# A change to a kernel

A Trainium2 kernel in raw Bass for eight cores. Each change is traced through the code before it is run; then its result is given, and at the end why.

## The inputs

From the reference program:

~~~python
kernel_name = 'mk_seq_postln_d1_jaxref_1024_1702a1'
def setup_inputs(seed: int = 0):
    np.random.seed(seed)
    _w = jnp.asarray
    def _L0_attn_setup():
        import jax, jax.numpy as jnp
        import numpy as np
        NUM_HEADS = 16
        key = jax.random.key(seed)
        ks = jax.random.split(key, 5)
        B, L, D = (2, 2048, 1024)
        x = jax.random.normal(ks[0], (B, L, D), dtype=jnp.float32)
        s = 1.0 / np.sqrt(D)
        Wqkv_w = jax.random.normal(ks[1], (3 * D, D), dtype=jnp.float32) * s
        Wqkv_b = jax.random.normal(ks[2], (3 * D,), dtype=jnp.float32) * 0.01
        out_w = jax.random.normal(ks[3], (D, D), dtype=jnp.float32) * s
        out_b = jax.random.normal(ks[4], (D,), dtype=jnp.float32) * 0.01
        return {'x': x, 'Wqkv_w': Wqkv_w, 'Wqkv_b': Wqkv_b, 'out_w': out_w, 'out_b': out_b}
    _L0_attn_in = _L0_attn_setup()
    def _L0_ffn_setup():
        import jax, jax.numpy as jnp
        import numpy as np
        DIM = 1024
        HIDDEN = 3072
        SCALE = 1.0 / 127.0
        def _dequant(w_int, dtype):
            return w_int.astype(dtype) * jnp.asarray(SCALE, dtype)
        key = jax.random.key(seed)
        k_x, k_g, k_u, k_d = jax.random.split(key, 4)
        x = jax.random.normal(k_x, (4, 2048, DIM), dtype=jnp.float32)
        w_gate = jax.random.randint(k_g, (HIDDEN, DIM), -127, 128, dtype=jnp.int32)
        w_up = jax.random.randint(k_u, (HIDDEN, DIM), -127, 128, dtype=jnp.int32)
        w_down = jax.random.randint(k_d, (DIM, HIDDEN), -127, 128, dtype=jnp.int32)
        return {'x': x, 'w_gate': w_gate, 'w_up': w_up, 'w_down': w_down}
    _L0_ffn_in = _L0_ffn_setup()
    _d = {
        "L0_attn_x": _L0_attn_in["x"],
        "L0_attn_Wqkv_w": _L0_attn_in["Wqkv_w"],
        "L0_attn_Wqkv_b": _L0_attn_in["Wqkv_b"],
        "L0_attn_out_w": _L0_attn_in["out_w"],
        "L0_attn_out_b": _L0_attn_in["out_b"],
        "L0_ffn_w_gate": _L0_ffn_in["w_gate"],
        "L0_ffn_w_up": _L0_ffn_in["w_up"],
        "L0_ffn_w_down": _L0_ffn_in["w_down"],
    }
    _x0 = _d["L0_attn_x"]
    _d["L0_attn_x"] = jax.random.normal(jax.random.fold_in(jax.random.key(seed), 1), (16, 2048, 1024), dtype=_x0.dtype)
    del _x0
    return _d
~~~

## The kernel

This version passes the check below.

~~~python
import contextlib
import numpy as np
import concourse.bass as bass
import concourse.mybir as mybir
from concourse.bass_utils import run_bass_kernel_spmd
F32 = mybir.dt.float32
BF16 = mybir.dt.bfloat16
I32 = mybir.dt.int32
AF = mybir.ActivationFunctionType
ALU = mybir.AluOpType
P = 128
D = 1024
DC = D // P
H3 = 3072
H3C = H3 // P
HEADS = 16
L = 2048
SEQS = 2
CHUNKS = SEQS * L // P
TILES = CHUNKS // 4
SCALE_K = 0.125
SQ = 1.0 / 127.0
EPS = 1e-5
SC, YO, ST, TR = 2, 4, 6, 7
SEMAPHORES = (
    "const", "cols", "bias", "wo", "xf0", "xf1", "xr0", "xr1", "tm0", "tm1", "fm0", "fm1",
    "wqk0", "wqk1", "wqk2", "wqk3", "wqk4", "wqk5", "wqk6", "wqk7", "wv0", "wv1",
    "cv2", "cv3", "cv4", "cv5", "cvd",
    "pair0", "pair1", "pair2", "pair3", "pair4", "pair5",
    "wd0", "wd1", "wd2", "wd3", "wd4", "wd5", "wd6",
    "lf0", "lf1", "lt0", "lt1", "lt2", "lt3", "out0", "out1", "out2",
    "proj", "kev", "qev", "vev", "kscale", "sc", "mask", "y", "yev", "S", "Sev", "kT", "ktev",
    "op", "xob", "res", "sq", "mean", "var", "sqrt", "rstd", "ln", "x1T", "x1ev",
    "g", "u", "silu", "h", "dn",
)
def at_slot(h):
    return 8 * (h // 8) + 4 * (h % 2) + (h % 8) // 2
def s_evacs(G):
    return G - G // 16
def gu_bank(f, hc):
    if f == 0 and hc < 12:
        return 0
    return 4 * (f % 2) + 2 * (hc % 2)
def dn_bank(f, cc):
    side = f % 2 if cc >= 2 else 1 - f % 2
    return 4 * side + 2 * (cc % 2)
WD_LOADS = [(0, 4), (4, 8), (8, 12), (12, 16), (16, 19), (19, 21), (21, 24)]
WD_OF = [i for i, (a, b) in enumerate(WD_LOADS) for _ in range(a, b)]
def build_core_program():
    nc = bass.Bass("TRN2", target_bir_lowering=False, dynamic_dma_scratch_size=8192)
    x_h = nc.dram_tensor("x", [SEQS * L, D], F32, kind="ExternalInput").ap()
    xT_h = nc.dram_tensor("xT", [TILES, P, DC, 512], F32, kind="ExternalInput").ap()
    wqk_h = nc.dram_tensor("wqk", [8, P, DC * 256], F32, kind="ExternalInput").ap()
    wv_h = nc.dram_tensor("wv", [2, P, DC * 512], F32, kind="ExternalInput").ap()
    cols_h = nc.dram_tensor("cols", [P, 16], F32, kind="ExternalInput").ap()
    vb_h = nc.dram_tensor("vb", [1, D], F32, kind="ExternalInput").ap()
    wo_h = nc.dram_tensor("wo", [P, DC * D], F32, kind="ExternalInput").ap()
    ob_h = nc.dram_tensor("ob", [1, D], F32, kind="ExternalInput").ap()
    wgu_h = nc.dram_tensor("wgu", [6, P, 8192], I32, kind="ExternalInput").ap()
    wd_h = nc.dram_tensor("wd", [P, H3C * D], I32, kind="ExternalInput").ap()
    out_h = nc.dram_tensor("out", [SEQS * L, D], F32, kind="ExternalOutput").ap()
    wgu_scr = nc.dram_tensor("wgu_scr", [4, P, 8192], BF16, kind="Internal").ap()
    wd_scr = nc.dram_tensor("wd_scr", [P, H3C * D], BF16, kind="Internal").ap()
    x1t_scr = nc.dram_tensor("x1t_scr", [CHUNKS, P, D], BF16, kind="Internal").ap()
    x1f_scr = nc.dram_tensor("x1f_scr", [CHUNKS, P, D], BF16, kind="Internal").ap()
    probe = nc.alloc_sbuf_tensor("_base_probe", [P, 4], F32)
    top = [nc.lookup_mloc(probe).addr]
    def put(name, shape, dtype, offset):
        return nc.alloc_sbuf_tensor_at(name, shape, dtype, offset=offset)
    def at(name, shape, dtype):
        o = (top[0] + 63) // 64 * 64
        n = 1
        for s in shape[1:]:
            n *= s
        top[0] = o + n * mybir.dt.size(dtype)
        return put(name, shape, dtype, o), o
    wqk, base = at("wqk_bf", [P, 8, DC, 256], BF16)
    wv, _ = at("wv_bf", [P, 2, DC, 512], BF16)
    pairs = [None, None]
    pairs += [put("wgu%d" % j, [P, 2, DC, 512], BF16, base + 16384 * (j - 2)) for j in (2, 3, 4)]
    pairs[0], _ = at("wgu0", [P, 2, DC, 512], BF16)
    pairs[1], _ = at("wgu1", [P, 2, DC, 512], BF16)
    wo, base = at("wo_bf", [P, DC, D], BF16)
    pairs.append(put("wgu5", [P, 2, DC, 512], BF16, base))
    qk0, h_base = at("qk0", [P, 16, 512], BF16)
    v0, _ = at("v0", [P, 4, D], BF16)
    h_fm = put("h_fm", [P, H3C, 512], BF16, h_base)
    v1, wd_base = at("v1", [P, 4, D], BF16)
    qk1, _ = at("qk1", [P, 16, 512], BF16)
    at_sb, _ = at("at_sb", [P, 2, HEADS, P], BF16)
    k_tm, _ = at("k_tm", [P, 2, D], BF16)
    y_fm, _ = at("y_fm", [P, DC, P], BF16)
    x1f, _ = at("x1f", [P, 2, D], BF16)
    S_sb, _ = at("S_sb", [P, 512], BF16)
    vb_bc, _ = at("vb_bc", [P, D], BF16)
    ob_bc, _ = at("ob_bc", [P, D], BF16)
    top[0] = wd_base + H3C * D * 2
    wd = put("wd_bf", [P, H3C, D], BF16, wd_base)
    qk, v = (qk0, qk1), (v0, v1)
    x_fm, base = at("x_fm", [P, 2, DC, 512], BF16)
    x1_fm = put("x1_fm", [P, 2, 4, DC, P], BF16, base)
    h1f, _ = at("h1f", [P, 3, D], F32)
    xr, base = at("xr", [P, 2, D], F32)
    x1_in = put("x1_in", [P, 4, D], BF16, base)
    x1_tm, _ = at("x1_tm", [P, 2, D], BF16)
    silu_s, _ = at("silu_s", [P, 2, 512], BF16)
    sqs, _ = at("sqs", [P, D], BF16)
    ident, _ = at("ident", [P, P], BF16)
    mask, _ = at("mask", [P, P], BF16)
    cols, _ = at("cols_sb", [P, 16], F32)
    ones, _ = at("ones", [1, P], BF16)
    zeros, _ = at("zeros", [1, 512], BF16)
    eps, _ = at("eps", [P, 1], F32)
    stats, _ = at("stats", [P, 3, 8], F32)
    assert top[0] <= 229376, top[0]
    ps = nc.alloc_psum_tensor("ps", [P, 8, 512], F32)
    tr = ps[:, TR, :].bitcast(BF16)
    mask8 = mask[:].unsqueeze(1).to_broadcast([P, 8, P])
    def two(b):
        return ps[:, b:b + 2, :].rearrange("p a n -> p (a n)")
    with contextlib.ExitStack() as ctx:
        sem = {n: ctx.enter_context(nc.semaphore(n)) for n in SEMAPHORES}
        block = ctx.enter_context(nc.Block())
        @block.tensor
        def _(e):
            def projection(T, idx):
                b = idx % 2
                if idx == 0:
                    e.wait_ge(sem["xf%d" % (T % 2)], 16 * (T // 2 + 1))
                if T > 0 and idx < 2:
                    e.wait_ge(sem["vev"], 8 * T - 1 + idx)
                if idx < 16:
                    i = idx // 2
                    oc = i if b else 8 + i
                    if idx >= 2:
                        e.wait_ge(sem["qev" if b else "kev"], 8 * T + i)
                    if T == 0 and i % 2 == 0:
                        e.wait_ge(sem["wqk%d" % (oc // 2)], 16)
                    for kc in range(DC):
                        ins = e.matmul(ps[:, b, :], wqk[:, oc // 2, kc, (oc % 2) * P:(oc % 2 + 1) * P],
                                       x_fm[:, T % 2, kc, :], start=(kc == 0), stop=(kc == DC - 1))
                else:
                    s, n2 = (idx - 16) // 2, idx % 2
                    if idx < 18:
                        e.wait_ge(sem["qev" if b else "kev"], 8 * T + 8)
                        if T == 0:
                            e.wait_ge(sem["wv%d" % n2], 16)
                    else:
                        e.wait_ge(sem["vev"], 8 * T + idx - 17)
                    for kc in range(DC):
                        ins = e.matmul(ps[:, b, :], x_fm[:, T % 2, kc, s * P:(s + 1) * P],
                                       wv[:, n2, kc, :], start=(kc == 0), stop=(kc == DC - 1))
                ins.then_inc(sem["proj"], 1)
            def gate(f, hc):
                n = 24 * f + hc
                b = gu_bank(f, hc)
                if hc == 0:
                    e.wait_ge(sem["lf%d" % (f % 2)], 16 * (f // 2 + 1))
                if f == 0 and hc % 4 == 0:
                    e.wait_ge(sem["pair%d" % (hc // 4)], 16)
                if f == 0 and hc == 0:
                    e.wait_ge(sem["vev"], 8 * TILES - 1)
                elif f == 0 and hc <= 12:
                    e.wait_ge(sem["silu"], hc)
                elif f == 0 and hc == 13:
                    e.wait_ge(sem["mask"], 2 * CHUNKS)
                elif hc < 2:
                    e.wait_ge(sem["res"], CHUNKS + 4 * (f - 1) + hc + 1)
                else:
                    e.wait_ge(sem["silu"], n - 1)
                for kc in range(DC):
                    ins = e.matmul(ps[:, b, :], pairs[hc // 4][:, 0, kc, (hc % 4) * P:(hc % 4 + 1) * P],
                                   x1_fm[:, f % 2, :, kc, :], start=(kc == 0), stop=(kc == DC - 1))
                ins.then_inc(sem["g"], 1)
            def up(f, hc):
                n = 24 * f + hc
                b = gu_bank(f, hc) + 1
                if f == 0 and hc == 0:
                    e.wait_ge(sem["vev"], 8 * TILES)
                elif f == 0 and hc <= 12:
                    e.wait_ge(sem["h"], hc)
                elif hc >= 2 and not (f == 0 and hc == 13):
                    e.wait_ge(sem["h"], n - 1)
                for kc in range(DC):
                    ins = e.matmul(ps[:, b, :], pairs[hc // 4][:, 1, kc, (hc % 4) * P:(hc % 4 + 1) * P],
                                   x1_fm[:, f % 2, :, kc, :], start=(kc == 0), stop=(kc == DC - 1))
                ins.then_inc(sem["u"], 1)
            def fill(G, k):
                T, idx = G // 4, 6 * (G % 4) + k
                if T < TILES - 1:
                    projection(T + 1, idx)
                elif idx % 2 == 0:
                    gate(0, idx // 2)
                else:
                    up(0, idx // 2)
            def scores(G, half):
                T, c = G // 4, G % 4
                if c == 0 and half == 0:
                    e.wait_ge(sem["kev"], 8 * T + 8)
                    e.wait_ge(sem["qev"], 8 * T + 8)
                if 2 * G + half > 0:
                    e.wait_ge(sem["mask"], 2 * G + half)
                for h in range(8 * half, 8 * half + 8):
                    r0, q = 64 * (h % 2), (h % 8) // 2
                    ins = e.matmul(ps[:, SC + h % 2, q * P:(q + 1) * P],
                                   qk[T % 2][r0:r0 + 64, 8 + h // 2, c * P:(c + 1) * P],
                                   qk[T % 2][r0:r0 + 64, h // 2, c * P:(c + 1) * P],
                                   start=(q == 0), stop=(q == 3), skip_group_check=True)
                ins.then_inc(sem["sc"], 1)
            def attend(G):
                T, c, g = G // 4, G % 4, G % 16
                e.wait_ge(sem["mask"], 2 * G + 2)
                e.wait_ge(sem["vev"], 8 * T + 2 * c + 2)
                if G > 0:
                    e.wait_ge(sem["res"], G)
                for h in range(HEADS):
                    r0, pair = 64 * (h % 2), h // 2
                    ins = e.matmul(ps[r0:r0 + 64, YO + pair // 4, (pair % 4) * P:(pair % 4 + 1) * P],
                                   v[T % 2][:, c, h * 64:(h + 1) * 64], at_sb[:, G % 2, at_slot(h), :],
                                   start=(pair % 4 == 0), stop=(g == 0), skip_group_check=True)
                if g > 0:
                    e.wait_ge(sem["Sev"], s_evacs(G))
                    for h in range(HEADS):
                        r0, pair = 64 * (h % 2), h // 2
                        ins = e.matmul(ps[r0:r0 + 64, YO + pair // 4, (pair % 4) * P:(pair % 4 + 1) * P],
                                       S_sb[r0:r0 + 64, pair * 64:(pair + 1) * 64],
                                       qk[T % 2][r0:r0 + 64, pair, c * P:(c + 1) * P],
                                       start=False, stop=True, skip_group_check=True)
                ins.then_inc(sem["y"], 1)
            def update_state(G):
                T, c, g = G // 4, G % 4, G % 16
                if g == 15:
                    return
                e.wait_ge(sem["ktev"], G + 1)
                if g == 0:
                    if G > 0:
                        e.wait_ge(sem["Sev"], s_evacs(G - 1))
                    e.matmul(ps[:, ST, :], ones[0:1, :], zeros[0:1, :], start=True, stop=True,
                             skip_group_check=True)
                for h in range(HEADS):
                    r0, pair = 64 * (h % 2), h // 2
                    ins = e.matmul(ps[r0:r0 + 64, ST, pair * 64:(pair + 1) * 64],
                                   k_tm[:, G % 2, h * 64:(h + 1) * 64], v[T % 2][:, c, h * 64:(h + 1) * 64],
                                   start=False, stop=(g == 14), skip_group_check=True)
                ins.then_inc(sem["S"], 1)
            def out_projection(G):
                e.wait_ge(sem["yev"], G + 1)
                if G == 0:
                    e.wait_ge(sem["wo"], 16)
                for n2 in range(2):
                    for kc in range(DC):
                        ins = e.matmul(ps[:, YO + n2, :], y_fm[:, kc, :], wo[:, kc, n2 * 512:(n2 + 1) * 512],
                                       start=(kc == 0), stop=(kc == DC - 1))
                ins.then_inc(sem["op"], 1)
            def k_transposes(G):
                T, c = G // 4, G % 4
                if c == 0:
                    e.wait_ge(sem["kev"], 8 * T + 8)
                if G > 2:
                    e.wait_ge(sem["x1ev"], G - 2)
                for fc in range(DC):
                    ins = e.transpose(tr[:, fc * P:(fc + 1) * P], qk[T % 2][:, 8 + fc, c * P:(c + 1) * P], ident[:])
                ins.then_inc(sem["kT"], 1)
            def x1_transposes(G):
                e.wait_ge(sem["ln"], G + 1)
                e.wait_ge(sem["ktev"], min(G + 3, CHUNKS))
                if G > 0:
                    e.wait_ge(sem["x1ev"], G)
                for fc in range(DC):
                    ins = e.transpose(tr[:, fc * P:(fc + 1) * P], x1_tm[:, G % 2, fc * P:(fc + 1) * P], ident[:])
                ins.then_inc(sem["x1T"], 1)
            def down(f, cc):
                b = dn_bank(f, cc)
                n = CHUNKS + 4 * f + cc
                if cc >= 2:
                    e.wait_ge(sem["h"], 24 * f + 21 + cc)
                elif f > 0:
                    e.wait_ge(sem["res"], n - 1)
                elif cc == 0:
                    e.wait_ge(sem["res"], CHUNKS)
                else:
                    e.wait_ge(sem["x1ev"], CHUNKS)
                    e.wait_ge(sem["Sev"], s_evacs(CHUNKS - 1))
                for hc in range(H3C):
                    if cc == 0:
                        e.wait_ge(sem["h"], 24 * f + hc + 1)
                        if f == 0:
                            e.wait_ge(sem["wd%d" % WD_OF[hc]], 16)
                    for n2 in range(2):
                        ins = e.matmul(ps[:, b + n2, :], h_fm[:, hc, cc * P:(cc + 1) * P],
                                       wd[:, hc, n2 * 512:(n2 + 1) * 512],
                                       start=(hc == 0), stop=(hc == H3C - 1))
                ins.then_inc(sem["dn"], 1)
            e.wait_ge(sem["const"], 7)
            for idx in range(24):
                projection(0, idx)
                if idx == 18:
                    scores(0, 0)
                if idx == 20:
                    scores(0, 1)
                if idx == 22:
                    k_transposes(0)
            for G in range(CHUNKS):
                more = G + 1 < CHUNKS
                if more:
                    scores(G + 1, 0)
                fill(G, 0)
                attend(G)
                update_state(G)
                fill(G, 1)
                if more:
                    scores(G + 1, 1)
                fill(G, 2)
                out_projection(G)
                if more:
                    k_transposes(G + 1)
                fill(G, 3)
                if G > 0:
                    x1_transposes(G - 1)
                fill(G, 4)
                fill(G, 5)
            for hc in range(12, H3C):
                gate(0, hc)
                up(0, hc)
                if hc == 13:
                    x1_transposes(CHUNKS - 1)
            for f in range(TILES):
                for hc in range(H3C if f else 0):
                    gate(f, hc)
                    up(f, hc)
                for cc in range(4):
                    down(f, cc)
        @block.vector
        def _(e):
            def q_evacuation(T, i):
                e.wait_ge(sem["proj"], 24 * T + 2 * i + 2)
                e.tensor_scalar(qk[T % 2][:, i, :], ps[:, 1, :], 1.0, cols[:, i:i + 1],
                                ALU.mult, ALU.add).then_inc(sem["qev"], 1)
            def v_evacuation(T, j):
                e.wait_ge(sem["proj"], 24 * T + 16 + j + 1)
                s, n2 = j // 2, j % 2
                e.tensor_tensor(v[T % 2][:, s, n2 * 512:(n2 + 1) * 512], ps[:, n2, :],
                                vb_bc[:, n2 * 512:(n2 + 1) * 512], ALU.add).then_inc(sem["vev"], 1)
            def hidden(f, hc):
                n = 24 * f + hc
                e.wait_ge(sem["silu"], n + 1)
                e.wait_ge(sem["u"], n + 1)
                e.tensor_tensor(h_fm[:, hc, :], silu_s[:, n % 2, :], ps[:, gu_bank(f, hc) + 1, :],
                                ALU.mult).then_inc(sem["h"], 1)
            def fill(G, k):
                T, idx = G // 4, 6 * (G % 4) + k
                if T == TILES - 1:
                    if idx % 2:
                        hidden(0, idx // 2)
                elif idx >= 16:
                    v_evacuation(T + 1, idx - 16)
                elif idx % 2:
                    q_evacuation(T + 1, idx // 2)
            def causal(G, half):
                e.wait_ge(sem["sc"], 2 * G + half + 1)
                e.tensor_tensor(at_sb[:, G % 2, 8 * half:8 * half + 8, :],
                                ps[:, SC:SC + 2, :].rearrange("p a (b q) -> p (a b) q", q=P),
                                mask8, ALU.mult).then_inc(sem["mask"], 1)
            def residual(G):
                e.wait_ge(sem["op"], G + 1)
                e.wait_ge(sem["xob"], G + 1)
                if G > 2:
                    e.wait_ge(sem["ln"], G - 2)
                e.scalar_tensor_tensor(h1f[:, G % 3, :], two(YO), 1.0, xr[:, G % 2, :], ALU.mult, ALU.add,
                                       accum_out=stats[:, G % 3, 0:1]).then_inc(sem["res"], 1)
            def residual2(f, cc):
                n = CHUNKS + 4 * f + cc
                q = 4 * f + cc
                e.wait_ge(sem["dn"], q + 1)
                e.wait_ge(sem["lt%d" % cc], 16 * (f + 1))
                if q > 2:
                    e.wait_ge(sem["out%d" % (n % 3)], 16 * (q // 3))
                else:
                    e.wait_ge(sem["ln"], n - 2)
                e.scalar_tensor_tensor(h1f[:, n % 3, :], two(dn_bank(f, cc)), SQ * SQ, x1_in[:, cc, :],
                                       ALU.mult, ALU.add,
                                       accum_out=stats[:, n % 3, 0:1]).then_inc(sem["res"], 1)
            def moments(n):
                st = stats[:, n % 3, :]
                e.wait_ge(sem["res"], n + 1)
                e.tensor_scalar_mul(st[:, 2:3], st[:, 0:1], -1.0 / (D * D)).then_inc(sem["mean"], 1)
                e.tensor_scalar_mul(st[:, 3:4], st[:, 0:1], -1.0 / D).then_inc(sem["mean"], 1)
                e.wait_ge(sem["mean"], 2 * n + 2)
                e.wait_ge(sem["sq"], n + 1)
                e.scalar_tensor_tensor(st[:, 4:5], st[:, 0:1], st[:, 2:3], st[:, 1:2],
                                       ALU.mult, ALU.add).then_inc(sem["var"], 1)
            def reciprocal(n):
                e.wait_ge(sem["sqrt"], n + 1)
                e.reciprocal(stats[:, n % 3, 6:7], stats[:, n % 3, 5:6]).then_inc(sem["rstd"], 1)
            def x1_evacuation(G):
                e.wait_ge(sem["x1T"], G + 1)
                if G > 1:
                    e.wait_ge(sem["fm%d" % (G % 2)], 16 * (G // 2))
                e.tensor_copy(x1f[:, G % 2, :], tr).then_inc(sem["x1ev"], 1)
            e.wait_ge(sem["cols"], 16)
            e.tensor_scalar_mul(cols[:, 8:16], cols[:, 8:16], SCALE_K).then_inc(sem["kscale"], 1)
            e.wait_ge(sem["bias"], 32)
            e.wait_ge(sem["const"], 7)
            for idx in range(24):
                if idx >= 16:
                    v_evacuation(0, idx - 16)
                elif idx % 2:
                    q_evacuation(0, idx // 2)
                if idx == 18:
                    causal(0, 0)
                if idx == 20:
                    causal(0, 1)
            for G in range(CHUNKS):
                more = G + 1 < CHUNKS
                if more:
                    causal(G + 1, 0)
                fill(G, 0)
                fill(G, 1)
                if more:
                    causal(G + 1, 1)
                fill(G, 2)
                residual(G)
                fill(G, 3)
                moments(G)
                if G > 0:
                    x1_evacuation(G - 1)
                reciprocal(G)
                fill(G, 4)
                fill(G, 5)
            for f in range(TILES):
                for hc in range(0 if f else 12, H3C):
                    hidden(f, hc)
                    if f == 0 and hc == 13:
                        x1_evacuation(CHUNKS - 1)
                    if f > 0 and hc == 1:
                        reciprocal(CHUNKS + 4 * f - 1)
                for cc in range(4):
                    residual2(f, cc)
                    moments(CHUNKS + 4 * f + cc)
                    if cc < 3 or f == TILES - 1:
                        reciprocal(CHUNKS + 4 * f + cc)
        @block.scalar
        def _(e):
            def k_evacuation(T, i):
                e.wait_ge(sem["proj"], 24 * T + 2 * i + 1)
                e.activation(qk[T % 2][:, 8 + i, :], ps[:, 0, :], AF.Identity, bias=cols[:, 8 + i:9 + i],
                             scale=SCALE_K).then_inc(sem["kev"], 1)
            def silu(f, hc):
                n = 24 * f + hc
                e.wait_ge(sem["g"], n + 1)
                if n > 1:
                    e.wait_ge(sem["h"], n - 1)
                e.activation(silu_s[:, n % 2, :], ps[:, gu_bank(f, hc), :], AF.Silu,
                             scale=SQ).then_inc(sem["silu"], 1)
            def fill(G, k):
                T, idx = G // 4, 6 * (G % 4) + k
                if idx % 2 == 0:
                    if T == TILES - 1:
                        silu(0, idx // 2)
                    elif idx < 16:
                        k_evacuation(T + 1, idx // 2)
            def square(n):
                e.wait_ge(sem["res"], n + 1)
                e.activation(sqs[:], h1f[:, n % 3, :], AF.Square, scale=1.0 / 32.0,
                             accum_out=stats[:, n % 3, 1:2]).then_inc(sem["sq"], 1)
            def root(n):
                e.wait_ge(sem["var"], n + 1)
                e.activation(stats[:, n % 3, 5:6], stats[:, n % 3, 4:5], AF.Sqrt,
                             bias=eps[:]).then_inc(sem["sqrt"], 1)
            def k_tokens(G):
                e.wait_ge(sem["kT"], G + 1)
                e.activation(k_tm[:, G % 2, :], tr, AF.Copy).then_inc(sem["ktev"], 1)
            e.wait_ge(sem["kscale"], 1)
            e.wait_ge(sem["const"], 7)
            for idx in range(0, 16, 2):
                k_evacuation(0, idx // 2)
            k_tokens(0)
            for G in range(CHUNKS):
                fill(G, 0)
                e.wait_ge(sem["y"], G + 1)
                e.activation(y_fm[:].rearrange("p a n -> p (a n)"), two(YO), AF.Copy).then_inc(sem["yev"], 1)
                if (G + 1) % 16 > 0:
                    e.wait_ge(sem["S"], s_evacs(G + 1))
                    e.activation(S_sb[:], ps[:, ST, :], AF.Copy).then_inc(sem["Sev"], 1)
                fill(G, 2)
                if G + 1 < CHUNKS:
                    k_tokens(G + 1)
                square(G)
                root(G)
                fill(G, 4)
            for f in range(TILES):
                for hc in range(0 if f else 12, H3C):
                    silu(f, hc)
                    if f > 0 and hc == 1:
                        root(CHUNKS + 4 * f - 1)
                for cc in range(4):
                    square(CHUNKS + 4 * f + cc)
                    if cc < 3 or f == TILES - 1:
                        root(CHUNKS + 4 * f + cc)
        @block.gpsimd
        def _(e):
            def load_x_fm(T):
                if T > 1:
                    e.wait_ge(sem["proj"], 24 * (T - 1))
                e.dma_start(out=x_fm[:, T % 2, :, :], in_=xT_h[T],
                            max_dma_last_dim=8192).then_inc(sem["xf%d" % (T % 2)], 16)
            def convert(k):
                if k < 16:
                    c = slice((k % 4) * 2048, (k % 4 + 1) * 2048)
                    e.dma_start(out=wgu_scr[k // 4][:, c], in_=wgu_h[2 + k // 4][:, c],
                                max_dma_last_dim=8192).then_inc(sem["cv%d" % (2 + k // 4)], 16)
                elif k < 28:
                    c = slice((k - 16) * 2048, (k - 15) * 2048)
                    e.dma_start(out=wd_scr[:, c], in_=wd_h[:, c],
                                max_dma_last_dim=8192).then_inc(sem["cvd"], 16)
            def add_bias(G):
                e.wait_ge(sem["xr%d" % (G % 2)], 16 * (G // 2 + 1))
                e.tensor_tensor(xr[:, G % 2, :], xr[:, G % 2, :], ob_bc[:], ALU.add).then_inc(sem["xob"], 1)
            def normalise(n, dest):
                st = stats[:, n % 3, :]
                e.wait_ge(sem["rstd"], n + 1)
                e.tensor_scalar(dest, h1f[:, n % 3, :], st[:, 3:4], st[:, 6:7],
                                ALU.add, ALU.mult).then_inc(sem["ln"], 1)
            load_x_fm(0)
            for i in range(4):
                e.dma_start(out=wqk[:, 4 + i, :, :], in_=wqk_h[4 + i],
                            max_dma_last_dim=8192).then_inc(sem["wqk%d" % (4 + i)], 16)
                e.dma_start(out=wqk[:, i, :, :], in_=wqk_h[i],
                            max_dma_last_dim=8192).then_inc(sem["wqk%d" % i], 16)
            e.dma_start(out=vb_bc[:], in_=vb_h.partition_broadcast(P)).then_inc(sem["bias"], 16)
            e.dma_start(out=ob_bc[:], in_=ob_h.partition_broadcast(P)).then_inc(sem["bias"], 16)
            for n2 in range(2):
                e.dma_start(out=wv[:, n2, :, :], in_=wv_h[n2],
                            max_dma_last_dim=8192).then_inc(sem["wv%d" % n2], 16)
            e.memset(ident[:], 0.0).then_inc(sem["const"], 1)
            e.wait_ge(sem["const"], 1)
            e.affine_select(out=ident[:], in_=ident[:], compare_op=ALU.not_equal, fill=1.0, base=0,
                            pattern=[[-1, P]], channel_multiplier=1).then_inc(sem["const"], 1)
            e.memset(mask[:], 1.0).then_inc(sem["const"], 1)
            e.wait_ge(sem["const"], 3)
            e.affine_select(out=mask[:], in_=mask[:], compare_op=ALU.is_ge, fill=0.0, base=0,
                            pattern=[[1, P]], channel_multiplier=-1).then_inc(sem["const"], 1)
            e.memset(ones[:], 1.0).then_inc(sem["const"], 1)
            e.memset(zeros[:], 0.0).then_inc(sem["const"], 1)
            e.memset(eps[:], EPS).then_inc(sem["const"], 1)
            e.dma_start(out=wo[:], in_=wo_h, max_dma_last_dim=8192).then_inc(sem["wo"], 16)
            load_x_fm(1)
            e.wait_ge(sem["bias"], 32)
            add_bias(0)
            for G in range(CHUNKS):
                T = G // 4
                if G + 1 < CHUNKS:
                    add_bias(G + 1)
                if G % 4 == 0 and T + 2 < TILES:
                    load_x_fm(T + 2)
                if G in (1, 2):
                    e.dma_start(out=pairs[G - 1][:].rearrange("p a b c -> p (a b c)"), in_=wgu_h[G - 1],
                                max_dma_last_dim=8192).then_inc(sem["pair%d" % (G - 1)], 16)
                if G >= 3:
                    convert(2 * (G - 3))
                    convert(2 * (G - 3) + 1)
                if G > 1:
                    e.wait_ge(sem["tm%d" % (G % 2)], 16 * (G // 2))
                    e.wait_ge(sem["x1T"], G - 1)
                normalise(G, x1_tm[:, G % 2, :])
            for n in range(CHUNKS, 2 * CHUNKS):
                normalise(n, h1f[:, n % 3, :])
        @block.sync
        def _(e):
            def load_xr(G):
                if G > 1:
                    e.wait_ge(sem["res"], G - 1)
                e.dma_start(out=xr[:, G % 2, :], in_=x_h[G * P:(G + 1) * P, :]).then_inc(sem["xr%d" % (G % 2)], 16)
            def store_x1(G):
                e.wait_ge(sem["ln"], G + 1)
                e.dma_start(out=x1t_scr[G], in_=x1_tm[:, G % 2, :]).then_inc(sem["tm%d" % (G % 2)], 16)
            def store_x1f(G):
                e.wait_ge(sem["x1ev"], G + 1)
                e.dma_start(out=x1f_scr[G], in_=x1f[:, G % 2, :]).then_inc(sem["fm%d" % (G % 2)], 16)
            def load_x1f(f):
                e.wait_ge(sem["fm0"], 16 * (2 * f + 2))
                e.wait_ge(sem["fm1"], 16 * (2 * f + 2))
                if f < 2:
                    e.wait_ge(sem["proj"], 24 * (TILES - 1 + f))
                else:
                    e.wait_ge(sem["u"], 24 * (f - 1))
                e.dma_start(out=x1_fm[:, f % 2, :, :, :].rearrange("p s k t -> p s (k t)"),
                            in_=x1f_scr[4 * f:4 * f + 4].rearrange("s p n -> p s n"),
                            ).then_inc(sem["lf%d" % (f % 2)], 16)
            def load_x1(f, cc):
                n = CHUNKS + 4 * f + cc
                e.wait_ge(sem["tm%d" % (cc % 2)], 16 * (2 * f + cc // 2 + 1))
                if f > 0:
                    e.wait_ge(sem["res"], n - 3)
                e.dma_start(out=x1_in[:, cc, :], in_=x1t_scr[4 * f + cc]).then_inc(sem["lt%d" % cc], 16)
            def load_pair(j):
                e.wait_ge(sem["cv%d" % j], 64)
                e.dma_start(out=pairs[j][:].rearrange("p a b c -> p (a b c)"),
                            in_=wgu_scr[j - 2]).then_inc(sem["pair%d" % j], 16)
            def load_wd(i):
                a, b = WD_LOADS[i]
                e.dma_start(out=wd[:, a:b, :].rearrange("p a n -> p (a n)"),
                            in_=wd_scr[:, a * D:b * D]).then_inc(sem["wd%d" % i], 16)
            def store_out(q):
                n = CHUNKS + q
                e.wait_ge(sem["ln"], n + 1)
                e.dma_start(out=out_h[q * P:(q + 1) * P, :], in_=h1f[:, n % 3, :]).then_inc(sem["out%d" % (n % 3)], 16)
            e.dma_start(out=cols[:], in_=cols_h).then_inc(sem["cols"], 16)
            load_xr(0)
            load_xr(1)
            for G in range(CHUNKS):
                if G == CHUNKS - 6:
                    load_x1f(0)
                if G == CHUNKS - 4:
                    e.wait_ge(sem["proj"], 24 * TILES)
                    load_pair(2)
                    load_pair(3)
                    load_pair(4)
                    load_x1f(1)
                if G + 2 < CHUNKS:
                    load_xr(G + 2)
                store_x1(G)
                if G > 0:
                    store_x1f(G - 1)
            e.wait_ge(sem["op"], CHUNKS)
            e.wait_ge(sem["xob"], CHUNKS)
            load_pair(5)
            e.wait_ge(sem["cvd"], 16 * 12)
            for i in (6, 0, 1, 2, 3, 4):
                load_wd(i)
            e.wait_ge(sem["res"], CHUNKS)
            for cc in range(4):
                load_x1(0, cc)
            store_x1f(CHUNKS - 1)
            e.wait_ge(sem["fm0"], 16 * CHUNKS // 2)
            e.wait_ge(sem["fm1"], 16 * CHUNKS // 2)
            load_wd(5)
            for f in range(TILES):
                if f > 0 and f + 1 < TILES:
                    load_x1f(f + 1)
                for cc in range(4):
                    if f + 1 < TILES:
                        load_x1(f + 1, cc)
                    store_out(4 * f + cc)
            e.wait_ge(sem["out0"], 16 * 11)
            e.wait_ge(sem["out1"], 16 * 10)
            e.wait_ge(sem["out2"], 16 * 11)
    return nc
_NC_CACHE = {}
def kernel(L0_attn_x, L0_attn_Wqkv_w, L0_attn_Wqkv_b, L0_attn_out_w,
           L0_attn_out_b, L0_ffn_w_gate, L0_ffn_w_up, L0_ffn_w_down):
    x = np.ascontiguousarray(np.asarray(L0_attn_x, dtype=np.float32))
    wqkv = np.asarray(L0_attn_Wqkv_w, np.float32)
    bias = np.asarray(L0_attn_Wqkv_b, np.float32)
    wqk = np.ascontiguousarray(wqkv[:2 * D].reshape(8, 256, DC, P).transpose(0, 3, 2, 1)).reshape(8, P, DC * 256)
    wv = np.ascontiguousarray(wqkv[2 * D:].reshape(2, 512, DC, P).transpose(0, 3, 2, 1)).reshape(2, P, DC * 512)
    cols = np.ascontiguousarray(bias[:2 * D].reshape(16, P).T)
    vb = np.ascontiguousarray(bias[2 * D:].reshape(1, D))
    wo = np.ascontiguousarray(np.asarray(L0_attn_out_w, np.float32).reshape(D, DC, P)
                              .transpose(2, 1, 0)).reshape(P, DC * D)
    ob = np.ascontiguousarray(np.asarray(L0_attn_out_b, np.float32).reshape(1, D))
    gu = np.stack([np.asarray(L0_ffn_w_gate, np.int32), np.asarray(L0_ffn_w_up, np.int32)])
    wgu = np.ascontiguousarray(gu.reshape(2, 6, 512, DC, P).transpose(1, 4, 0, 3, 2)).reshape(6, P, 8192)
    wd = np.ascontiguousarray(np.asarray(L0_ffn_w_down, np.int32).reshape(D, H3C, P)
                              .transpose(2, 1, 0)).reshape(P, H3C * D)
    if "nc" not in _NC_CACHE:
        _NC_CACHE["nc"] = build_core_program()
    nc = _NC_CACHE["nc"]
    in_maps = []
    for core in range(8):
        xc = x[2 * core:2 * core + 2].reshape(SEQS * L, D)
        xT = np.ascontiguousarray(xc.reshape(TILES, 512, DC, P).transpose(0, 3, 2, 1))
        in_maps.append({
            "x": np.ascontiguousarray(xc), "xT": xT, "wqk": wqk, "wv": wv, "cols": cols, "vb": vb,
            "wo": wo, "ob": ob, "wgu": wgu, "wd": wd,
        })
    res = run_bass_kernel_spmd(nc, in_maps, core_ids=list(range(8)))
    return np.concatenate([r["out"].reshape(SEQS, L, D) for r in res.results], axis=0)
~~~

## The check

Each version is built for the chip and then run in the instruction-level simulator with its race detector on. The run must end, and the outputs must be finite and agree with the reference within bounds. A version can fail by a data race, a semaphore race, a deadlock, NaN or inf, wrong values, a read of memory that it has not written, or a refusal by the build. The simulator fills memory that was never written with NaN and refuses most reads of bytes that still belong to an earlier tile.

## Change 1, to the kernel above

~~~diff
--- before.py
+++ after.py
@@ -23,13 +23,13 @@
 EPS = 1e-5
 SC, YO, ST, TR = 2, 4, 6, 7
 SEMAPHORES = (
-    "const", "cols", "bias", "wo", "xf0", "xf1", "xr0", "xr1", "tm0", "tm1", "fm0", "fm1",
+    "const", "cols", "bias", "wo", "xf0", "xf1", "xr0", "xr1", "kt0", "kt1", "tm0", "tm1", "fm0", "fm1",
     "wqk0", "wqk1", "wqk2", "wqk3", "wqk4", "wqk5", "wqk6", "wqk7", "wv0", "wv1",
     "cv2", "cv3", "cv4", "cv5", "cvd",
     "pair0", "pair1", "pair2", "pair3", "pair4", "pair5",
     "wd0", "wd1", "wd2", "wd3", "wd4", "wd5", "wd6",
     "lf0", "lf1", "lt0", "lt1", "lt2", "lt3", "out0", "out1", "out2",
-    "proj", "kev", "qev", "vev", "kscale", "sc", "mask", "y", "yev", "S", "Sev", "kT", "ktev",
+    "proj", "kev", "qev", "vev", "kscale", "sc", "mask", "y", "yev", "S", "Sev",
     "op", "xob", "res", "sq", "mean", "var", "sqrt", "rstd", "ln", "x1T", "x1ev",
     "g", "u", "silu", "h", "dn",
 )
@@ -82,11 +82,13 @@
     pairs[1], _ = at("wgu1", [P, 2, DC, 512], BF16)
     wo, base = at("wo_bf", [P, DC, D], BF16)
     pairs.append(put("wgu5", [P, 2, DC, 512], BF16, base))
-    qk0, h_base = at("qk0", [P, 16, 512], BF16)
+    q0, h_base = at("q0", [P, DC, 512], BF16)
+    k0, _ = at("k0", [P, 4, DC, P], BF16)
     v0, _ = at("v0", [P, 4, D], BF16)
     h_fm = put("h_fm", [P, H3C, 512], BF16, h_base)
     v1, wd_base = at("v1", [P, 4, D], BF16)
-    qk1, _ = at("qk1", [P, 16, 512], BF16)
+    q1, _ = at("q1", [P, DC, 512], BF16)
+    k1, _ = at("k1", [P, 4, DC, P], BF16)
     at_sb, _ = at("at_sb", [P, 2, HEADS, P], BF16)
     k_tm, _ = at("k_tm", [P, 2, D], BF16)
     y_fm, _ = at("y_fm", [P, DC, P], BF16)
@@ -96,7 +98,7 @@
     ob_bc, _ = at("ob_bc", [P, D], BF16)
     top[0] = wd_base + H3C * D * 2
     wd = put("wd_bf", [P, H3C, D], BF16, wd_base)
-    qk, v = (qk0, qk1), (v0, v1)
+    q_fm, k_fm, v = (q0, q1), (k0, k1), (v0, v1)
     x_fm, base = at("x_fm", [P, 2, DC, 512], BF16)
     x1_fm = put("x1_fm", [P, 2, 4, DC, P], BF16, base)
     h1f, _ = at("h1f", [P, 3, D], F32)
@@ -203,8 +205,8 @@
                 for h in range(8 * half, 8 * half + 8):
                     r0, q = 64 * (h % 2), (h % 8) // 2
                     ins = e.matmul(ps[:, SC + h % 2, q * P:(q + 1) * P],
-                                   qk[T % 2][r0:r0 + 64, 8 + h // 2, c * P:(c + 1) * P],
-                                   qk[T % 2][r0:r0 + 64, h // 2, c * P:(c + 1) * P],
+                                   k_fm[T % 2][r0:r0 + 64, c, h // 2, :],
+                                   q_fm[T % 2][r0:r0 + 64, h // 2, c * P:(c + 1) * P],
                                    start=(q == 0), stop=(q == 3), skip_group_check=True)
                 ins.then_inc(sem["sc"], 1)
             def attend(G):
@@ -224,14 +226,14 @@
                         r0, pair = 64 * (h % 2), h // 2
                         ins = e.matmul(ps[r0:r0 + 64, YO + pair // 4, (pair % 4) * P:(pair % 4 + 1) * P],
                                        S_sb[r0:r0 + 64, pair * 64:(pair + 1) * 64],
-                                       qk[T % 2][r0:r0 + 64, pair, c * P:(c + 1) * P],
+                                       q_fm[T % 2][r0:r0 + 64, pair, c * P:(c + 1) * P],
                                        start=False, stop=True, skip_group_check=True)
                 ins.then_inc(sem["y"], 1)
             def update_state(G):
                 T, c, g = G // 4, G % 4, G % 16
                 if g == 15:
                     return
-                e.wait_ge(sem["ktev"], G + 1)
+                e.wait_ge(sem["kt%d" % (G % 2)], 16 * (G // 2 + 1))
                 if g == 0:
                     if G > 0:
                         e.wait_ge(sem["Sev"], s_evacs(G - 1))
@@ -252,18 +254,8 @@
                         ins = e.matmul(ps[:, YO + n2, :], y_fm[:, kc, :], wo[:, kc, n2 * 512:(n2 + 1) * 512],
                                        start=(kc == 0), stop=(kc == DC - 1))
                 ins.then_inc(sem["op"], 1)
-            def k_transposes(G):
-                T, c = G // 4, G % 4
-                if c == 0:
-                    e.wait_ge(sem["kev"], 8 * T + 8)
-                if G > 2:
-                    e.wait_ge(sem["x1ev"], G - 2)
-                for fc in range(DC):
-                    ins = e.transpose(tr[:, fc * P:(fc + 1) * P], qk[T % 2][:, 8 + fc, c * P:(c + 1) * P], ident[:])
-                ins.then_inc(sem["kT"], 1)
             def x1_transposes(G):
                 e.wait_ge(sem["ln"], G + 1)
-                e.wait_ge(sem["ktev"], min(G + 3, CHUNKS))
                 if G > 0:
                     e.wait_ge(sem["x1ev"], G)
                 for fc in range(DC):
@@ -298,8 +290,6 @@
                     scores(0, 0)
                 if idx == 20:
                     scores(0, 1)
-                if idx == 22:
-                    k_transposes(0)
             for G in range(CHUNKS):
                 more = G + 1 < CHUNKS
                 if more:
@@ -312,8 +302,6 @@
                     scores(G + 1, 1)
                 fill(G, 2)
                 out_projection(G)
-                if more:
-                    k_transposes(G + 1)
                 fill(G, 3)
                 if G > 0:
                     x1_transposes(G - 1)
@@ -334,7 +322,7 @@
         def _(e):
             def q_evacuation(T, i):
                 e.wait_ge(sem["proj"], 24 * T + 2 * i + 2)
-                e.tensor_scalar(qk[T % 2][:, i, :], ps[:, 1, :], 1.0, cols[:, i:i + 1],
+                e.tensor_scalar(q_fm[T % 2][:, i, :], ps[:, 1, :], 1.0, cols[:, i:i + 1],
                                 ALU.mult, ALU.add).then_inc(sem["qev"], 1)
             def v_evacuation(T, j):
                 e.wait_ge(sem["proj"], 24 * T + 16 + j + 1)
@@ -443,8 +431,8 @@
         def _(e):
             def k_evacuation(T, i):
                 e.wait_ge(sem["proj"], 24 * T + 2 * i + 1)
-                e.activation(qk[T % 2][:, 8 + i, :], ps[:, 0, :], AF.Identity, bias=cols[:, 8 + i:9 + i],
-                             scale=SCALE_K).then_inc(sem["kev"], 1)
+                e.activation(k_fm[T % 2][:, :, i, :], ps[:, 0, :].rearrange("p (c t) -> p c t", t=P), AF.Identity,
+                             bias=cols[:, 8 + i:9 + i], scale=SCALE_K).then_inc(sem["kev"], 1)
             def silu(f, hc):
                 n = 24 * f + hc
                 e.wait_ge(sem["g"], n + 1)
@@ -467,14 +455,10 @@
                 e.wait_ge(sem["var"], n + 1)
                 e.activation(stats[:, n % 3, 5:6], stats[:, n % 3, 4:5], AF.Sqrt,
                              bias=eps[:]).then_inc(sem["sqrt"], 1)
-            def k_tokens(G):
-                e.wait_ge(sem["kT"], G + 1)
-                e.activation(k_tm[:, G % 2, :], tr, AF.Copy).then_inc(sem["ktev"], 1)
             e.wait_ge(sem["kscale"], 1)
             e.wait_ge(sem["const"], 7)
             for idx in range(0, 16, 2):
                 k_evacuation(0, idx // 2)
-            k_tokens(0)
             for G in range(CHUNKS):
                 fill(G, 0)
                 e.wait_ge(sem["y"], G + 1)
@@ -483,8 +467,6 @@
                     e.wait_ge(sem["S"], s_evacs(G + 1))
                     e.activation(S_sb[:], ps[:, ST, :], AF.Copy).then_inc(sem["Sev"], 1)
                 fill(G, 2)
-                if G + 1 < CHUNKS:
-                    k_tokens(G + 1)
                 square(G)
                 root(G)
                 fill(G, 4)
@@ -577,6 +559,15 @@
             def store_x1f(G):
                 e.wait_ge(sem["x1ev"], G + 1)
                 e.dma_start(out=x1f_scr[G], in_=x1f[:, G % 2, :]).then_inc(sem["fm%d" % (G % 2)], 16)
+            def k_tokens(G):
+                T, c = G // 4, G % 4
+                if c == 0:
+                    e.wait_ge(sem["kev"], 8 * T + 8)
+                if G > 1:
+                    e.wait_ge(sem["S"], s_evacs(G - 1))
+                e.dma_start_transpose(k_tm[:, G % 2, :].rearrange("p (a n) -> p a n", n=P),
+                                      k_fm[T % 2][:, c, :, :].rearrange("p a n -> p (a n)"),
+                                      ).then_inc(sem["kt%d" % (G % 2)], 16)
             def load_x1f(f):
                 e.wait_ge(sem["fm0"], 16 * (2 * f + 2))
                 e.wait_ge(sem["fm1"], 16 * (2 * f + 2))
@@ -608,7 +599,10 @@
             e.dma_start(out=cols[:], in_=cols_h).then_inc(sem["cols"], 16)
             load_xr(0)
             load_xr(1)
+            k_tokens(0)
             for G in range(CHUNKS):
+                if G + 1 < CHUNKS:
+                    k_tokens(G + 1)
                 if G == CHUNKS - 6:
                     load_x1f(0)
                 if G == CHUNKS - 4:
~~~

### Trace

**1. The diff, hunk by hunk.**
- `SEMAPHORES`: adds `kt0`, `kt1`; drops `kT`, `ktev`. The count is unchanged.
- SBUF: each `qk` tensor becomes `q0`/`q1` (8192 bytes) followed by `k0`/`k1` laid out `[P, 4, DC, P]` (8192 bytes).
- `scores`, `attend`, `q_evacuation`, `k_evacuation`: operands renamed; K is written with a strided output.
- `update_state`: waits on `kt%d` at `16 * (G // 2 + 1)`.
- `k_transposes`, its calls, and the `ktev` wait in `x1_transposes` are removed.
- The scalar `k_tokens` is removed; a sync `k_tokens` uses `dma_start_transpose` into `k_tm[:, G % 2]`, and runs one chunk ahead.

**2. Space and layout.** 8192 + 8192 equals the old 16384 per tile, so no total moves. `h_fm` (24576 bytes) still covers `q0`, `k0`, `v0` exactly. From `wd_base`: `v1` 0–8192, `q1` to 16384, `k1` to 24576, `at_sb` to 32768, `k_tm` to 36864. One `wd` row is 2048 bytes, so `k1` lies under rows 8–11 and `k_tm` under rows 16–17.

**3. Are K values written and read under the same index?** `k_evacuation(T, i)` writes `k_fm[:, c, i, t]` from column `c*128+t` of bank 0; both sides are `[128, 4, 128]`. `scores` reads `k_fm[r0:r0+64, c, h // 2, :]`, which is pair `h // 2`, tokens of chunk c. This matches the old `8 + h // 2` column block, so the values agree.

**4. Is the transpose legal and right?** The source is `[128, 1024]` bf16 in SBUF with free index `fc*128 + token`; the destination is `[128, 8, 128]` in SBUF. The wanted result is `k_tm[token, fc*128 + feature]`, which is the block transpose of each 128×128. The Trainium skill's DMA page asks for an HWDGE queue, an SBUF destination, a 2-byte dtype, partitions in multiples of 16 and 32-byte alignment; sync and these tiles meet that. Only one queue issues transposes, so the two-stream corruption does not arise. How the builder validates the 3-D output is not printed.

**5. Can the sync queue hang?** `k_tokens(0)` waits `kev >= 8`, reached by the scalar prologue. `k_tokens(1)` waits on nothing. In loop G=1, `k_tokens(2)` waits `S >= s_evacs(1) = 1`, set by `update_state(0)`, which needs only `kt0 >= 16`. It sits after `store_x1(0)`, which needs `ln >= 1` from PE iteration 0. In general `k_tokens(G+1)` sits behind `store_x1(G-1)` and `store_x1f(G-2)`, both fed before PE iteration G+1. At G=27, `k_tokens(28)` needs `kev >= 64`, whose last evacuation is idx 14 in iteration 26. At G=28, `k_tokens(29)` precedes the `proj` wait at 192, itself met by iteration 27. There is no cycle.

**6. Is the TR bank still ordered without `ktev`?** Only `x1_transposes` writes it now. It waits `x1ev >= G` before chunk G, and `x1_evacuation` waits `x1T`. The removed `ktev` wait protected a writer that no longer exists, so this suspicion falls away.

**7. Does the `k_tm` slot come free in time?** `k_tokens(G)` waits `S >= s_evacs(G - 1)`. For G=5 that is 4, meaning `update_state(0..3)`, including the reader of slot 1. That reader waited for `kt1 >= 32`, hence for DMA 3. In this ordinary trip both the old reader and the old writing DMA are finished.

**8. What about chunks where `update_state` returns early?** With G=15, g=15, `if g == 15: return` stands before the `kt1` wait, yet `k_tokens(15)` is still issued in sync loop 14. No instruction waits for `kt1 >= 128`. The next `kt1` wait is `update_state(17)`, at 144.

`k_tokens(17)` writes the same slot 1 and waits only `S >= s_evacs(16) = 15`, which is the increment of `update_state(14)`. That one waited on `kt0`, not on DMA 15. So DMA 15 and DMA 17 both write `k_tm[:, 1]` with no wait for DMA 15's own count between them. The Trainium skill's DMA page says that two DMAs on one queue are not ordered in completion and that the completion semaphore is the order available.

**9. Is there also a conflict that does not rest on queue order?** DMA 15 reads `k_fm[1][:, 3]` (T=3, c=3). `k_evacuation(5, 0)` runs in scalar `fill(16, 0)` and writes `k_fm[1][:, :, 0, :]`, including c=3. Its only wait is `proj >= 121`. PE issues that projection in `fill(16, 0)`, after `scores(17, 0)` and before `update_state(16)`; its waits are `xf1`, `vev` and, through the scores, `mask`.

Could another chain reach DMA 15? `residual(15)` needs `xr1` for chunk 15, loaded in sync loop 13, before `k_tokens(15)` in loop 14. `x1_evacuation(14)` waits `fm0 >= 112`, whose last store is issued in loop 13. No chain covers even the issue of DMA 15. The old code had this order, since its transpose was a PE instruction ahead of these projections. A write over an unfinished read is therefore unordered.

For ordinary tile edges the order holds: chunk 11's DMA is awaited by `update_state(11)` on PE before `projection(4, 0)` in `fill(12, 0)`.

**10. The last chunk.** G=31 has g=15 as well, so `kt1 >= 256` is never awaited. After the loop sync waits on `op`, `xob`, `cvd`, then issues `load_wd(2)` over rows 8–11 (`k1`, the source of DMA 31) and `load_wd(4)` over rows 16–18 (`k_tm`, its destination). None of those waits comes from `kt1`. This is a second unordered pair, with DMA writes on both buffers.

**11. Semaphore counts.** `kt1 >= 144` needs all nine DMAs 1, 3, …, 17, so it cannot pass early. Other waits on `kt0`/`kt1` have at most their own DMA outstanding. No mixed-increment fault appears here.

**12. Weighing.** Layout, values, queue progress and the transpose operands hold up. The faults are the unawaited transposes of chunks 15 and 31. The first met is around chunks 15–17: `k_evacuation(5, 0)` against the read by DMA 15. In time these two may sit far apart, so values would likely be right, but nothing orders them, and a race detector that goes by ordering should report it. The remaining doubts are a build refusal of the transpose and a detector that accepts timing. The forecast is a data race.

Verdict before the run: it fails with a data race (chance of passing: 9 in 100).

### Result

The version failed with a data race.

~~~text
RaceCondition: Single-core race (core 0)
WRITE(k1_58) without proper synchronization with prior op READ(k1_58) that updates kt1 to 128, but this WRITE only waited on kt1 >= 112. The prior op is SDMA packets on HWDGE queue of SP (qSPDynamicHW) engines 0,1,2,3,4,5,6,7,8,9,10,11,12,13,14,15 (#59 on engine 0).
Prior Instruction I-13509 :  SP DmaTransposeAnt out=[dt.bfloat16@k_tm_60_set+1024:[[2048, 128], [128, 8], [1, 128]]] in=[dt.bfloat16@k1_58_set+3072:[[4096, 128], [1, 1024]]] tile_src_rows=16 tile_src_cols=128  update:S[kt1]+=16
Current Instruction I-12191 : ACT Activation out=[dt.bfloat16@k1_58_set:[[4096, 128], [1024, 4], [1, 128]]] in=[dt.float32@ps_set:[[4096, 128], [1, 512]], dt.float32@cols_sb_77_set+8:[[16, 128], [1, 1]], 0.125, 0] func=ActivationFunctionType.Identity  update:S[kev]++1
~~~

## Trying a fix

Steps 8 and 9 found this. `k1_58` is `k_fm[1]`, I-13509 is the transpose of chunk 15 (`kt1` to 128), and I-12191 is `k_evacuation(5, 0)`, covered only to 112. Moving the PE wait above the early return also cures steps 8 and 10.

~~~diff
--- before.py
+++ after.py
@@ -232,7 +232,7 @@
             def update_state(G):
                 T, c, g = G // 4, G % 4, G % 16
+                e.wait_ge(sem["kt%d" % (G % 2)], 16 * (G // 2 + 1))
                 if g == 15:
                     return
-                e.wait_ge(sem["kt%d" % (G % 2)], 16 * (G // 2 + 1))
                 if g == 0:
                     if G > 0:
~~~

PE now waits `kt1 >= 128` before projection(5, 0), whose `proj` count releases the K write. DMA 17 follows through `op`, `res`, `rstd` and `ln >= 16`, which `store_x1(15)` awaits. `kt1 >= 256` precedes the last `op`, so the `wd` loads follow DMA 31. Both transposes are issued a chunk early, so no wait cycle appears, and no space changes. Wrong transpose values, not yet compared, are the main remaining risk; a pass is likely. Chance of passing: 86 in 100.

The patched version passed the check.

The run confirms that the moved `kt1` wait clears the report, and that values agree in simulation; the patched version was not run on a chip. It cures the fault: TensorE now awaits transposes 15 and 31 before the `proj` and `op` counts that release their buffers. Sync still issues both although nothing uses their results, and TensorE gives up running on past them. Not issuing them is another place to mend, with the later `kt1` counts recounted.

## Why change 1 failed

Deciding rule, from the Trainium skill's DMA page: a DMA has finished only when its full completion count arrives.

The kernel before change 1 transposed chunk 15 on TensorE, ahead of the projection whose `proj` count the evacuation awaits.

On a chip the named pair could only spoil a transpose that nothing uses. Transpose 17 writes the same slot 1 with no wait for 15's own count.

The trace in hindsight. Steps 8 and 9 decided it: the early return, and the exact pair reported.

Step 6 is false in "Only `x1_transposes` writes it now": `down(0, 1)` writes banks 6 and 7, and `up(1, 1)` bank 7. The order there holds, since `down(0, 1)` waits `x1ev` ≥ 32. The same step says that the removed `ktev` wait protected a writer; it guarded ScalarE's read of the bank in the old `k_tokens`, and that read is gone too.

Step 4 left the builder's view of the 3-D output open; the message shows the instruction built as `[128, 8, 128]`, and the pass of the patched version with the same operands supports its values in simulation.

The second fault, 31 against the `wd` loads, was not named by the message. The patched version still issues transposes 15 and 31, but orders both through TensorE's wait.

To carry over. When a transpose moves from TensorE to a DMA, check for every issued DMA that its completion is ordered before its source is rewritten or its destination reused, above all in iterations where the consumer that holds the wait for its full count returns early.
